# A change to a kernel

A Trainium2 kernel in raw Bass. Each change is traced through the code before it is run; then its result is given, and at the end why.

## The inputs

The reference program's inputs, by name, type and shape:

~~~text
x: float32 [4096, 128]
adj: float32 [4096, 4096]
L0_gnn_d_list: float32 [3, 4096]
L0_gnn_weight: float32 [128, 128]
L0_gnn_filt: float32 [3, 4096]
L0_gnn_bias: float32 [128]
L1_gnn_t: float32 [1]
L1_gnn_alpha: float32 [1]
L1_gnn_W: float32 [128, 128]
L1_gnn_b: float32 [128]
L2_gnn_W1: float32 [128, 128]
L2_gnn_b1: float32 [128]
L2_gnn_W2: float32 [128, 128]
L2_gnn_b2: float32 [128]
L3_gnn_W: float32 [128, 256]
L3_gnn_b: float32 [128]
~~~

## The kernel

This version passes the check below. Parts that the changes do not touch are left out, as marked.

~~~python
from contextlib import ExitStack
import concourse.bass as bass
from concourse import mybir
F32 = mybir.dt.float32
F16 = mybir.dt.float16
BF16 = mybir.dt.bfloat16
U32 = mybir.dt.uint32
ALU = mybir.AluOpType
ACT = mybir.ActivationFunctionType
AXX = mybir.AxisListType.X
P = 128
CHUNK = 512
TPC = CHUNK // P
KEPT = 7
UNIT = 5
STORES = [(0, 3), (3, 5)]
LAG = 4
ROW_PIECES = 2
X_PARTS = 4
TOP = 4
WIDE = 4
WIDE5 = 6
REGION_TILES = 5
TILE_SLOTS = 8
LATE_ORDER = [4, 3, 2, 0, 1]
NEAR_BANKS = 3
LAST = 5
X3_BUFFERS = 3
WIDE_AT = {8: 0, 9: 1, 11: 2, 12: 7, 14: 3, **{i: i - 8 for i in range(16, 32)}}
FIRST_NEAR = 5
SUMS_AHEAD = 4
FINISH_AT = {(6, 0): 0, (6, 9): 1, (6, 18): 2, (6, 27): 3, (7, 4): 4, (7, 13): 5, (7, 22): 6}
RESIDUAL_AT = {(0, 2): [0], (0, 3): [1], (0, 4): [2], (1, 1): [3], **{(c, 3): [c + 3] for c in range(1, 5)}}
PROJECT4_AT = {(4, 6): 1, (4, 15): 2, (4, 26): 3, (5, 12): 4, (6, 12): 5, (7, 12): 6}
WIDE_REST = [4, 5, 6, 24, 25, 26, 27, 28, 29, 30, 31]
LATE_AT = {25: 0, 27: 1, 29: 2}
A_SCALE = 64.0
Z_SCALE = 16.0
Y_SCALE = {-1: 256.0, 0: 16.0, 1: 128.0, 2: 512.0, 3: 512.0, 4: 128.0}
OPERAND = [0, 1, 0, 1, 1, 0]
def gnn_kernel(nc, x, adj, d_list, w0, filt, bias0, alpha, w1, b1, wz, bz, w2, b2, w3, b3, out):
    N, D = x.shape
    JD = d_list.shape[0]
    KT = N // P
    NCH = N // CHUNK
    NAT_UNITS = KT // TPC
    XT_PART = KT // X_PARTS
    UPC = (KT - KEPT) // UNIT
    assert D == P and UPC * UNIT + KEPT == KT and NCH % 2 == 0
    at_dram = nc.dram_tensor("at_scratch", [NCH, UPC, P, UNIT * 2 * CHUNK], F16).ap()
    x_dram = [None, nc.dram_tensor("x1_scratch", [N, D], F32).ap(), nc.dram_tensor("x2_scratch", [N, D], F32).ap(),
              nc.dram_tensor("x3_scratch", [N, D], F32).ap()]
    x_dram[0] = x
    y_dram = nc.dram_tensor("y_scratch", [N, D], F32).ap()
    part_dram = nc.dram_tensor("part_scratch", [NCH, P, CHUNK], F32).ap()
    with ExitStack() as ctx:
        def sb(name, shape, dt):
            return ctx.enter_context(nc.sbuf_tensor(name, shape, dt))
        def ps(name, shape, dt=F32):
            return ctx.enter_context(nc.psum_tensor(name, shape, dt))
        def sem(name):
            return ctx.enter_context(nc.semaphore(name))
# ... lines 63 to 66 left out
        ring = [region[:, s * slot_elems:(s + 1) * slot_elems].rearrange("p (k h n) -> p k h n", k=UNIT, h=2)
                for s in range(UPC)]
# ... lines 69 to 78 left out
        def chunk_buffer(s):
            at = (REGION_TILES + s) * tile_elems
            return region[:, at:at + tile_elems].bitcast(F32).rearrange("p (t f) -> p t f", t=TPC)
# ... lines 82 to 87 left out
        def res_rows(half, c0, chunks):
            held = yop[0][:, half, c0 * TPC:(c0 + chunks) * TPC, :].rearrange("p t f -> p (t f)")
            return held.bitcast(F32).rearrange("p (c t f) -> p c t f", c=chunks, t=TPC // 2)
# ... lines 91 to 135 left out
        S = bias[3][:, :].rearrange("p (t r) -> p t r", r=TOP)
        def idx8(i):
            return idx_homes[i // idx_tiles].bitcast(U32).rearrange("p (t r) -> p t r", r=8)[:, i % idx_tiles, :]
# ... lines 139 to 144 left out
        def sq_bank(par):
            return pt[3][:, :].bitcast(BF16)[0:3, par * CHUNK:(par + 1) * CHUNK]
# ... lines 147 to 151 left out
        def late_acc(p, c):
            if p == 4:
                return wide[c] if c < WIDE else pt[c % 2][:, :]
            return wide5[c] if c < len(wide5) else wide[c - len(wide5)]
# ... lines 156 to 164 left out
        unit_loaded = [sem(f"unit_loaded{s}") for s in range(UPC)]
        unit_used = sem("unit_used")
        acc_full, hT_ready, nat_full, nat_read = sem("acc_full"), sem("hT_ready"), sem("nat_full"), sem("nat_read")
# ... lines 168 to 170 left out
        xout_ready, xout_stored = sem("xout_ready"), sem("xout_stored")
# ... lines 172 to 184 left out
        late_loaded_unit = [sem(f"late_loaded_unit{s}") for s in range(UPC)]
        late_used = sem("late_used")
        res_loaded = sem("res_loaded")
        gath_used, x3_used = sem("gath_used"), sem("x3_used")
        x3_loaded = [sem(f"x3_loaded{t}") for t in range(X3_BUFFERS)]
        gath_loaded = [sem(f"gath_loaded{t}") for t in range(TPC)]
        def nth(passes, p, c):
            return passes.index(p) * NCH + c + 1
        ALL = [0, 1, 2, 3, 4, 5]
        XT = [2, 3, 4, 5]
        XTS = [2, 4, 5]
        XIN = [1, 2, 4, 5]
        XINL = [1, 2]
        YOP = [0, 1, 2, "y", 4]
        def early_tiles(c):
            return max(0, (c - 1) * TPC)
        UNITS1 = [(c, u, max(0, early_tiles(c) - KEPT - u * UNIT)) for c in range(NCH) for u in range(UPC)
                  if KEPT + (u + 1) * UNIT > early_tiles(c)]
        def units1(u):
            return [unit for unit in UNITS1 if unit[1] == u]
        def used1(k):
            return sum(1 for unit in UNITS1[:k + 1] if unit[1] < UPC - 1)
        LATE = ([(4, c, u) for c in range(WIDE, NCH) for u in range(UPC)]
                + [(5, c, u) for u in range(UPC) for c in range(WIDE5)]
                + [(5, c, u) for c in range(WIDE5, NCH) for u in range(UPC)])
        LATE_SLOTS = [LATE_ORDER[k % UPC] for k in range(len(LATE))]
        def ends_chunk(k):
            p, c, u = LATE[k]
            return u == UPC - 1 and not (p == 5 and c < WIDE5)
        def late_released(k):
            if ends_chunk(k):
                return acc_full, nth(ALL, *LATE[k][:2])
            return late_used, sum(1 for before in range(k + 1) if not ends_chunk(before))
        def late_loads(k):
            return LATE_SLOTS[:k + 1].count(LATE_SLOTS[k])
        def each_chunk(eng, body, unrolled=2):
            for c in range(unrolled):
                body(c, c % 2, c // 2)
            with eng.Fori(unrolled // 2, NCH // 2) as pair:
                body(pair * 2, 0, pair)
                body(pair * 2 + 1, 1, pair)
        def first(c):
            return isinstance(c, int) and c == 0
        def rows(t, c):
            return t[bass.ds(c * CHUNK, CHUNK), :].rearrange("(t p) f -> p t f", p=P)
        def per_row(v, c):
            return v[:, bass.ds(c * TPC, TPC)].unsqueeze(2).to_broadcast([P, TPC, D])
        def over_tiles(v):
            return v[:, :].unsqueeze(1).to_broadcast([P, TPC, D])
        PARAM_LOADS = [(t_nat[:, 0, :], w1), (t_nat[:, 1:3, :], w3.rearrange("o (h f) -> o h f", h=2)),
# ... lines 235 to 239 left out
        PARAMS = len(PARAM_LOADS)
        block = ctx.enter_context(nc.Block())
        @block.sync
        def _(sp):
            def load_natural(c, par, m):
                for u in range(NAT_UNITS):
                    s = u % 4
                    if not (isinstance(c, int) and c == 0 and u < 4):
                        before = c * NAT_UNITS + (u - 4) + 1
                        sp.wait_ge(tr_done, before * TPC)
                        sp.nop(nofuse=True)
                        sp.wait_ge(rows_summed_dve, before * ROW_PIECES)
                        sp.nop(nofuse=True)
                        sp.wait_ge(rows_summed_act, before * ROW_PIECES)
                    sp.dma_start(nat[s], adj[bass.ds(c * CHUNK, CHUNK), u * CHUNK:(u + 1) * CHUNK]
                                 .rearrange("(t p) k -> p t k", p=P)).then_inc(nat_loaded[s], 16)
                    if first(c) and u < X_PARTS:
                        q = slice(u * XT_PART, (u + 1) * XT_PART)
                        sp.dma_start(x0[:, q, :], x.rearrange("(t p) f -> p t f", p=P)[:, q, :]
                                     ).then_inc(x0_loaded[u], 16)
            each_chunk(sp, load_natural)
            def early_slot(u):
                done = (NCH - 1) * NAT_UNITS + min(6 + u, NAT_UNITS)
                sp.wait_ge(tr_done, done * TPC)
                sp.wait_ge(rows_summed_dve, done * ROW_PIECES)
                sp.wait_ge(rows_summed_act, done * ROW_PIECES)
                if u == UPC - 2:
                    sp.wait_ge(stage_used, NCH * (UPC - 1))
                if u == UPC - 1:
                    sp.wait_ge(acc_full, NCH)
                for s in range(2):
                    units = NCH * UPC // 2 if u >= UPC - 2 + s else (UPC + 1 - s) // 2
                    for part in range(len(STORES)):
                        sp.wait_ge(stage_stored[s][part], 16 * units)
            for k, (c, u, k0) in enumerate(UNITS1):
                if c == 0:
                    early_slot(u)
                else:
                    before = max(b for b in range(k) if UNITS1[b][1] == u)
                    if u == UPC - 1:
                        sp.wait_ge(acc_full, nth(ALL, 1, UNITS1[before][0]))
                    else:
                        sp.wait_ge(unit_used, used1(before))
                sp.dma_start(ring[u][:, k0:, :, :].rearrange("p k h n -> p (k h n)"),
                             at_dram[c, u, :, k0 * 2 * CHUNK:]).then_inc(unit_loaded[u], 16)
            def stream(p):
                def units(c, par, m):
                    for u in range(UPC):
                        if u == UPC - 1:
                            sp.wait_ge(acc_full, p * NCH + c)
                        elif p == 2 and first(c):
                            sp.wait_ge(unit_used, used1(UNITS1.index(units1(u)[-1])))
                        else:
                            sp.wait_ge(unit_used, used1(len(UNITS1)) + ((p - 2) * NCH + c - 1) * (UPC - 1) + u + 1)
                        sp.dma_start(ring[u].rearrange("p k h n -> p (k h n)"),
                                     at_dram[bass.ds(c, 1), u, :, :].rearrange("c p n -> (c p) n")
                                     ).then_inc(unit_loaded[u], 16)
                each_chunk(sp, units)
            stream(2)
            stream(3)
            sp.wait_ge(acc_full, 4 * NCH)
            def load_late(k):
                p, c, u = LATE[k]
                slot = LATE_SLOTS[k]
                if slot in LATE_SLOTS[:k]:
                    sp.wait_ge(*late_released(max(b for b in range(k) if LATE_SLOTS[b] == slot)))
                sp.dma_start(ring[slot].rearrange("p k h n -> p (k h n)"), at_dram[c, u, :, :]
                             ).then_inc(late_loaded_unit[slot], 16)
            for kt in range(KEPT, KT):
                u, k = divmod(kt - KEPT, UNIT)
                for c in range(WIDE):
                    n = (kt - KEPT) * WIDE + c
# ... lines 312 to 318 left out
                if kt in LATE_AT:
                    sp.wait_ge(near_used, KT - 1 if LATE_AT[kt] == 0 else KT)
                    load_late(LATE_AT[kt])
            sp.wait_ge(acc_full, nth(ALL, 4, WIDE - 1))
            sp.wait_ge(yop_ready, nth(YOP, "y", NCH - 1))
            sp.wait_ge(xT_full, nth(XT, 4, NCH - 1))
# ... lines 325 to 329 left out
        def _(pool):
# ... lines 331 to 341 left out
            def store_units(c, par, m):
                for u in range(UPC):
                    s = (par * UPC + u) % 2
                    for part, (k0, k1) in enumerate(STORES):
                        pool.wait_ge(low_done, c * KT + KEPT + u * UNIT + k1)
                        pool.nop(nofuse=True)
                        cols = slice(k0 * 2 * CHUNK, k1 * 2 * CHUNK)
                        pool.dma_start(at_dram[bass.ds(c, 1), u, :, cols].rearrange("c p n -> (c p) n"),
                                       stage_flat[s][:, cols]).then_inc(stage_stored[s][part], 16)
            each_chunk(pool, store_units)
            def load_xin(p, source, c, first):
                if not first:
                    pool.wait_ge(xin_free, nth(XIN, p, c) - 1)
                pool.nop(nofuse=True)
                pool.dma_start(xin[:, :, :], rows(source, c)).then_inc(xin_loaded, 16)
            def residual_pass(p, source):
                if p > 1:
                    pool.wait_ge(xout_stored, 16 * nth(XIN, p, -1))
                each_chunk(pool, lambda c, par, m: load_xin(p, source, c, p == 1 and isinstance(c, int) and c == 0))
            for c in range(NCH):
                if c == 2:
                    pool.wait_ge(part_stored, 16 * (NCH - 2))
                if c > 2:
                    pool.wait_ge(hT_ready, nth(ALL, 1, c - 1))
                if c >= 2:
                    pool.dma_start(xT[:, :], part_dram[c, :, :]).then_inc(part_loaded, 16)
                load_xin(1, x_dram[0], c, c == 0)
            residual_pass(2, x_dram[1])
            pool.wait_ge(xout_stored, 16 * nth(XIN, 2, NCH - 1))
            for dst, src in [(w2_sb[:, :], w2), (bias[4][:, :], b2.partition_broadcast(P)),
                             (bias[5][:, :], b3.partition_broadcast(P))]:
                pool.dma_start(dst, src).then_inc(late_loaded, 16)
            def load_x2(g):
                pool.dma_start(x2_in[g % 2], rows(x_dram[2], g)).then_inc(x2_loaded[g % 2], 16)
            pool.wait_ge(acc_full, 4 * NCH)
            load_x2(0)
            load_x2(1)
            steps = [0]
            def step(ins):
                steps[0] = steps[0] + 1
                ins.then_inc(chain_pool, 1)
                pool.wait_ge(chain_pool, steps[0])
            def distances(g_tiles, g):
                pool.wait_ge(near_used, (g + 1) * TPC)
                step(nc.gpsimd.tensor_scalar(S[:, g_tiles, :], top8[:, g_tiles, 0:TOP], -2.0 / (Z_SCALE * Z_SCALE), None,
                                             ALU.mult))
                step(nc.gpsimd.tensor_tensor(S[:, g_tiles, :], S[:, g_tiles, :],
                                             sq[:, g_tiles].unsqueeze(2).to_broadcast([P, TPC, TOP]), ALU.add))
                nc.gpsimd.tensor_scalar(S[:, g_tiles, :], S[:, g_tiles, :], 0.0, None, ALU.max).then_inc(d2_ready, 1)
            def degree_sums(g_tiles, g):
                pool.wait_ge(S_ready, 2 * g + 2)
                step(nc.gpsimd.tensor_tensor(droot[:, g_tiles], rs[:, g_tiles], S[:, g_tiles, 0], ALU.add))
                for r in range(1, TOP):
                    last = nc.gpsimd.tensor_tensor(droot[:, g_tiles], droot[:, g_tiles], S[:, g_tiles, r], ALU.add)
                    if r < TOP - 1:
                        step(last)
                last.then_inc(deg_ready, 1)
            def scales(g_tiles, g):
                pool.wait_ge(dinv_ready, g + 1)
                nc.gpsimd.tensor_tensor(S[:, g_tiles, :], S[:, g_tiles, :], dinv2[:, g_tiles].unsqueeze(2)
                                        .to_broadcast([P, TPC, TOP]), ALU.mult).then_inc(S_scaled, 1)
            def low_y(g_tiles, g):
                pool.wait_ge(yhi_ready, g + 1)
                pool.wait_ge(xT_full, nth(XT, 4, g))
                x2 = x2_in[g % 2]
                for t in range(TPC):
                    kt = g * TPC + t
                    last = nc.gpsimd.tensor_scalar(x2[:, t, :], x2[:, t, :], dinv2y[:, kt:kt + 1], None, ALU.mult)
                step(last)
                nc.gpsimd.tensor_tensor(yop[1][:, 1, g_tiles, :], x2, yop[1][:, 0, g_tiles, :], ALU.subtract
                                        ).then_inc(yop_ready, 1)
# ... lines 413 to 436 left out
            pool.wait_ge(gath_used, NCH * TPC)
            pool.wait_ge(xout_stored, 16 * nth(XIN, 4, NCH - 1))
            for c in range(NCH):
                if c >= X3_BUFFERS:
                    pool.wait_ge(x3_used, c - X3_BUFFERS + 1)
                pool.dma_start(gath[c % X3_BUFFERS], rows(x_dram[3], c)).then_inc(x3_loaded[c % X3_BUFFERS], 16)
        def act_epilogue(act, p, c, par):
            n = nth(ALL, p, c)
            if p in (2, 5):
                act.wait_ge(xT_full, nth(XT, p, c))
                if not (p == 2 and isinstance(c, int) and c == 0):
                    act.wait_ge(nat_full, n - 1)
                act.wait_ge(hT_ready, n - 1)
                turned = late_turn if p == 5 else pxT
                nc.scalar.activation(xT[:, :], turned[:, :], ACT.Copy,
                                     scale=one_alpha[:, 0:1] if p == 2 else 1.0).then_inc(xT_ready, 1)
            if p in (0, 3, 4, 5) or (p == 1 and isinstance(c, int) and c < 2):
                act.wait_ge(acc_full, n)
                if not (p == 0 and isinstance(c, int) and c == 0):
                    act.wait_ge(nat_full, n - 1)
                nc.scalar.activation(hT[:, :], late_acc(p, c) if p >= 4 else acc[par][:, :], ACT.Copy,
                                     scale=1.0 / (A_SCALE * Y_SCALE[p - 1])).then_inc(hT_ready, 1)
            if p in (1, 2, 5):
                act_finish(act, p, c)
        def act_finish(act, p, c):
            act.wait_ge(var_ready, nth(XIN, p, c))
            nc.scalar.activation(std[:, :], mv[:, :, 1], ACT.Sqrt, bias=eps_ln[:, 0:1]).then_inc(std_ready, 1)
            target = {1: x_dram[1], 2: x_dram[2], 4: x_dram[3], 5: out}[p]
            act.wait_ge(xout_ready, nth(XIN, p, c))
            act.nop(nofuse=True)
            act.dma_start(rows(target, c), xout[:, :, :]).then_inc(xout_stored, 16)
        @block.scalar
        def _(act):
# ... lines 470 to 472 left out
            def split_high(c, par, m):
                for kt in range(KT):
# ... lines 475 to 478 left out
                    else:
                        u = (kt - KEPT) // UNIT
                        s = (par * UPC + u) % 2
                        if (kt - KEPT) % UNIT == 0 and not (isinstance(c, int) and c * UPC + u < 2):
                            if u == 1:
                                act.wait_ge(acc_full, c)
                            else:
                                act.wait_ge(stage_used, c * (UPC - 1) + u - 1 if u > 1 else c * (UPC - 1))
                        for part, (k0, k1) in enumerate(STORES):
                            if (kt - KEPT) % UNIT == k0 and not (isinstance(c, int) and c * UPC + u < 2):
                                act.wait_ge(stage_stored[s][part], 16 * (m * UPC + (par * UPC + u) // 2))
                        dst = stage[s][:, (kt - KEPT) % UNIT, 0, :]
                    nc.scalar.activation(dst, pt[kt % 4][:, :], ACT.Copy, scale=A_SCALE).then_inc(high_done, 1)
                    if kt % 2 == 1:
                        u, t = divmod(kt, TPC)
                        n = c * NAT_UNITS * ROW_PIECES + u * ROW_PIECES + t // 2
                        if t == 1:
                            act.wait_ge(nat_loaded[u % 4], 16 * (c * 2 + u // 4 + 1))
                        if kt == 1 and not (isinstance(c, int) and c < 2):
                            act.wait_ge(rows_closed, c - 1)
                        if not (first(c) and u == 0):
                            act.wait_ge(rows_summed_act, n - 1)
                        discard = (xin, xout)[t // 2][:, :, :].rearrange("p t f -> p (t f)").bitcast(BF16)
                        nc.scalar.activation(discard[:, 0:CHUNK], nat[u % 4][:, t, :], ACT.Copy,
                                             accum_out=rs_part[par][:, u, t:t + 1]).then_inc(rows_summed_act, 1)
                    if kt == 7 and not first(c):
                        act_epilogue(act, 0, c - 1, 1 - par)
                    if kt == KT - 2 and not (isinstance(c, int) and c < 2):
                        act.wait_ge(part_full, c - 1)
                        if not isinstance(c, int) or c > 2:
                            act.wait_ge(part_stored, 16 * (c - 2))
                        nc.scalar.activation(xT[:, :], pxT[:, :], ACT.Copy, scale=1.0 / (A_SCALE * Y_SCALE[0])
                                             ).then_inc(part_ready, 1)
                        act.wait_ge(part_ready, c - 1)
                        act.dma_start(part_dram[bass.ds(c, 1), :, :].rearrange("c p n -> (c p) n"), xT[:, :]
                                      ).then_inc(part_stored, 16)
            each_chunk(act, split_high, 4)
            act_epilogue(act, 0, NCH - 1, 1)
            act.wait_ge(deg_ready, 1)
            nc.scalar.activation(droot[:, :], rs[:, :], ACT.Sqrt).then_inc(root_ready, 1)
            for p in (1, 2):
                each_chunk(act, lambda c, par, m, p=p: act_epilogue(act, p, c, par))
            def copy_squares(c, par):
                act.wait_ge(sqT_full, c + 1)
                nc.scalar.activation(sqT[0:3, bass.ds(c * CHUNK, CHUNK)], sq_bank(par), ACT.Copy).then_inc(sqT_ready, 1)
            def third(c, par, m):
                act_epilogue(act, 3, c, par)
                copy_squares(c, par)
            def copy_near(i, columns):
                for j in columns:
                    n = i * NCH + j
                    act.wait_ge(near_full, n + 1)
                    nc.scalar.activation(near[i % 2][:, j * CHUNK:(j + 1) * CHUNK], pt[n % NEAR_BANKS][:, :],
                                         ACT.Copy).then_inc(near_copied, 1)
# ... lines 533 to 542 left out
            def weights(g):
                tiles_g = slice(g * TPC, (g + 1) * TPC)
                act.wait_ge(d2_ready, g + 1)
                nc.scalar.activation(S[:, tiles_g, :], S[:, tiles_g, :], ACT.Sqrt, bias=eps_d2[:, 0:1]).then_inc(S_ready, 1)
                act.wait_ge(S_ready, 2 * g + 1)
                nc.scalar.activation(S[:, tiles_g, :], S[:, tiles_g, :], ACT.Exp, scale=-0.5).then_inc(S_ready, 1)
            def degrees(g):
                tiles_g = slice(g * TPC, (g + 1) * TPC)
                act.wait_ge(deg_ready, g + 2)
                nc.scalar.activation(droot[:, tiles_g], droot[:, tiles_g], ACT.Sqrt).then_inc(root_ready, 1)
            def turned_x2(g):
                act.wait_ge(xT_full, nth(XT, 4, g))
                if g > 0:
                    act.wait_ge(yw_full, g)
                nc.scalar.activation(xT[:, :], late_turn[:, :], ACT.Copy).then_inc(xT_ready, 1)
            def high_y(g):
                act.wait_ge(dinv_ready, g + 1)
                act.wait_ge(x2_loaded[g % 2], 16 * (g // 2 + 1))
                for t in range(TPC):
                    kt = g * TPC + t
                    last = nc.scalar.activation(yop[1][:, 0, kt, :], x2_in[g % 2][:, t, :], ACT.Copy,
                                                scale=dinv2y[:, kt:kt + 1])
                last.then_inc(yhi_ready, 1)
            def scale_yw(g):
                act.wait_ge(yw_full, g + 1)
                if g >= 2:
                    act.wait_ge(y_stored[g % 2], 16 * (g // 2))
                for t in range(TPC):
                    kt = g * TPC + t
                    last = nc.scalar.activation(yw[g % 2][:, t, :], util_nat[:, t, :], ACT.Copy,
                                                scale=dinv2[:, kt:kt + 1])
                last.then_inc(yw_ready, 1)
# ... lines 575 to 597 left out
            for c in range(NCH):
                act_epilogue(act, 5, c, None)
            act.wait_ge(xout_stored, 16 * nth(XIN, 5, NCH - 1))
        @block.vector
        def _(dve):
            count = [0]
            def step(ins):
                count[0] = count[0] + 1
                ins.then_inc(chain_dve, 1)
                dve.wait_ge(chain_dve, count[0])
            steps_of = {}
            start_of = {}
            def counted(kind, c, body):
                if isinstance(c, int) and c == 0:
                    start_of[kind] = count[0]
                else:
                    count[0] = c * steps_of[kind] + start_of[kind]
                before = count[0]
                body()
                if isinstance(c, int) and c == 0:
                    steps_of[kind] = count[0] - before
            def close(kind, chunks=NCH):
                count[0] = start_of[kind] + chunks * steps_of[kind]
            def split(p, src, c):
                buf = yop[OPERAND[p + 1]]
                hi, lo = buf[:, 0, bass.ds(c * TPC, TPC), :], buf[:, 1, bass.ds(c * TPC, TPC), :]
                step(nc.vector.tensor_scalar(hi, src, Y_SCALE[p], None, ALU.mult))
                nc.vector.scalar_tensor_tensor(lo, src, Y_SCALE[p], hi, ALU.mult, ALU.subtract).then_inc(yop_ready, 1)
            def layernorm(p, c):
                for t in range(TPC):
# ... lines 628 to 632 left out
                last.then_inc(var_ready, 1)
                dve.wait_ge(std_ready, nth(XIN, p, c))
                step(nc.vector.reciprocal(rstd[:, :], std[:, :]))
                if not (p == 1 and isinstance(c, int) and c == 0):
                    dve.wait_ge(xout_stored, 16 * (nth(XIN, p, c) - 1))
                for t in range(TPC):
                    last = nc.vector.tensor_scalar(xout[:, t, :], t_nat[:, t, :], mv[:, t, 0:1], rstd[:, t:t + 1],
                                                   ALU.subtract, ALU.mult)
                last.then_inc(xout_ready, 1)
                dve.wait_ge(xout_ready, nth(XIN, p, c))
            def residual_bias():
                dve.wait_ge(res_loaded, 16 * TPC)
                for half in range(2):
                    held = res_rows(half, 0, NCH).rearrange("p c t f -> p (c t) f")
                    step(nc.vector.tensor_tensor(held, held, bias[4][:, :].unsqueeze(1).to_broadcast([P, 2 * NCH, D]), ALU.add))
            def residual(c):
                dve.wait_ge(nat_full, nth(ALL, 4, c))
                for t in range(TPC):
                    half, within = divmod(t, TPC // 2)
                    held = res_rows(half, c, 1)[:, 0, within, :]
                    last = nc.vector.scalar_tensor_tensor(held, late_nat[:, t, :],
                                                          dinv2[:, c * TPC + t:c * TPC + t + 1], held, ALU.mult, ALU.add)
                last.then_inc(nat_read, 1)
            def mix_tile(c, t):
                dve.wait_ge(gath_loaded[t], 16 * TOP * (c + 1))
                step(nc.vector.tensor_tensor(gath[t], gath[t], S[:, c * TPC + t, :].unsqueeze(2)
                                             .to_broadcast([P, TOP, D]), ALU.mult))
                nc.vector.tensor_reduce(t_nat[:, t, :], gath[t].rearrange("p r f -> p f r"), AXX, ALU.add
                                        ).then_inc(gath_used, 1)
            def close_mix(c):
                dve.wait_ge(gath_used, (c + 1) * TPC)
                dve.wait_ge(nat_read, nth(ALL, 4, c))
                for half in range(2):
                    tiles_h = slice(half * TPC // 2, (half + 1) * TPC // 2)
                    last = nc.vector.tensor_tensor(t_nat[:, tiles_h, :], t_nat[:, tiles_h, :], res_rows(half, c, 1)[:, 0, :, :],
                                                   ALU.add)
                step(last)
                layernorm(4, c)
                split(4, xout[:, :, :], c)
            def epilogue(p, c, par):
                n = nth(ALL, p, c)
                if p == 2:
                    dve.wait_ge(xT_ready, nth(XTS, p, c))
                    dve.wait_ge(acc_full, n)
                    dve.wait_ge(nat_full, n - 1)
                    nc.vector.scalar_tensor_tensor(hT[:, :], acc[par][:, :], alpha_acc[:, 0:1], xT[:, :], ALU.mult,
                                                   ALU.add).then_inc(hT_ready, 1)
                if p == 1 and not (isinstance(c, int) and c < 2):
                    dve.wait_ge(part_loaded, 16 * (c - 1))
                    dve.wait_ge(acc_full, n)
                    dve.wait_ge(nat_full, n - 1)
                    nc.vector.scalar_tensor_tensor(hT[:, :], acc[par][:, :], 1.0 / (A_SCALE * Y_SCALE[0]), xT[:, :],
# ... lines 685 to 710 left out
                if p == 3:
                    if isinstance(c, int) and c == 0:
                        dve.wait_ge(xout_stored, 16 * nth(XIN, 2, NCH - 1))
                    else:
                        dve.wait_ge(xT_full, nth(XT, 3, c) - 1)
# ... lines 716 to 743 left out
            def y0_part(q):
                tiles_q = slice(q * XT_PART, (q + 1) * XT_PART)
                dve.wait_ge(x0_loaded[q], 16)
                step(nc.vector.tensor_scalar(yop[0][:, 0, tiles_q, :], x0[:, tiles_q, :], Y_SCALE[-1], None, ALU.mult))
                nc.vector.scalar_tensor_tensor(yop[0][:, 1, tiles_q, :], x0[:, tiles_q, :], Y_SCALE[-1],
                                               yop[0][:, 0, tiles_q, :], ALU.mult, ALU.subtract).then_inc(y0_ready, 1)
            def setup_products():
                for loaded in par_loaded:
                    dve.wait_ge(loaded, 16 * PARAMS // 2)
                step(nc.vector.tensor_tensor(hT[0:rows_j, P:2 * P], hT[0:rows_j, 0:P], hT[0:rows_j, P:2 * P], ALU.mult))
                step(nc.vector.tensor_tensor(hT[0:rows_j, 0:P], hT[0:rows_j, 0:P], hT[0:rows_j, P:2 * P], ALU.mult))
                dve.sem_inc(setup_dve, 1)
                nc.vector.tensor_scalar(one_alpha[:, :], alpha_c[:, :], -1.0, 1.0, ALU.mult, ALU.add).then_inc(setup_dve, 1)
                nc.vector.tensor_scalar(alpha_acc[:, :], alpha_c[:, :], 1.0 / (A_SCALE * Y_SCALE[1]), None,
                                        ALU.mult).then_inc(setup_dve, 1)
            def setup_copies():
                dve.wait_ge(setup_pe, 2)
                nc.vector.tensor_copy(wT[:, :, :], pxT[:, 0:3 * D].rearrange("p (w f) -> p w f", w=3)).then_inc(setup_dve, 1)
                nc.vector.tensor_reduce(scale[:, :], setup_rows.rearrange("p (j t) -> p t j", j=JD), AXX,
                                        ALU.add).then_inc(setup_dve, 1)
                dve.wait_ge(setup_dve, SETUP_DVE)
            y0_part(0)
            def scale_projected(c):
                dve.wait_ge(nat_full, nth(ALL, 0, c))
                nc.vector.tensor_tensor(t_nat[:, :, :], pnat[:, :, :], per_row(scale, c), ALU.mult).then_inc(nat_read, 1)
            def split_projected(c):
                dve.wait_ge(nat_read, nth(ALL, 0, c))
                split(0, t_nat[:, :, :], c)
            def split_low(c, par, m):
# ... lines 773 to 817 left out
            def epilogues(p):
                each_chunk(dve, lambda c, par, m: counted(p, c, lambda: epilogue(p, c, par)))
                close(p)
# ... lines 821 to 824 left out
            def search(i):
                dve.wait_ge(near_copied, (i + 1) * NCH)
                step(nc.vector.max(top8[:, i, :], near[i % 2]))
                nc.vector.max_index(idx8(i), top8[:, i, :], near[i % 2]).then_inc(near_used, 1)
            def inverse(g):
                g_tiles = slice(g * TPC, (g + 1) * TPC)
                dve.wait_ge(root_ready, g + 2)
                step(nc.vector.reciprocal(dinv2[:, g_tiles], droot[:, g_tiles]))
                nc.vector.tensor_scalar(dinv2y[:, g_tiles], dinv2[:, g_tiles], Y_SCALE[3], None, ALU.mult
                                        ).then_inc(dinv_ready, 1)
# ... lines 835 to 853 left out
        def pe_turn(pe, p, c, x3=None):
# ... lines 855 to 885 left out
            last.then_inc(xT_full, 1)
        def pe_project(pe, p, c):
            n = nth(ALL, p, c)
            pe.wait_ge(hT_ready, n)
            if p == 5:
                pe.wait_ge(xT_ready, nth(XTS, 5, c))
            if not (p == 0 and first(c)):
                pe.wait_ge(nat_read, n - 1)
            into = late_nat if p >= 4 else pnat[:, :, :]
            for t in range(TPC):
                h = hT[:, t * P:(t + 1) * P]
                if p == 1:
                    last = nc.tensor.transpose(into[:, t, :], h, ident[:, :])
                elif p == 5:
                    nc.tensor.matmul(into[:, t, :], xT[:, t * P:(t + 1) * P], wT[:, 1, :], start=True, stop=False)
                    last = nc.tensor.matmul(into[:, t, :], h, wT[:, 2, :], start=False, stop=True)
                else:
                    w = {0: w0_sb[:, :], 2: wT[:, 0, :], 3: wz_sb[:, :], 4: w2_sb[:, :]}[p]
                    last = nc.tensor.matmul(into[:, t, :], h, w, start=True, stop=True)
            last.then_inc(nat_full, 1)
        def pe_project_x2(pe, g):
            pe.wait_ge(xT_ready, nth(XTS, 4, g))
            for t in range(TPC):
                last = nc.tensor.matmul(util_nat[:, t, :], xT[:, t * P:(t + 1) * P], w2_sb[:, :], start=True, stop=True)
            last.then_inc(yw_full, 1)
        def pe_squares(pe, c, par):
            pe.wait_ge(sq_ready, c + 1)
            if not (isinstance(c, int) and c < 2):
                pe.wait_ge(sqT_ready, c - 1)
            for t in range(TPC):
                last = nc.tensor.transpose(sq_bank(par)[:, t * P:(t + 1) * P], sq_parts[par][:, t, :], ident16)
            last.then_inc(sqT_full, 1)
        TURN_AT = {2: 2, 3: 20}
        PROJECT_AT = {0: 11, 1: 4, 2: 10, 3: 3}
        SQUARES_AT = 26
        def pe_epilogue_at(pe, kt, p, c):
            if TURN_AT.get(p) == kt:
                pe_turn(pe, p, c)
            if PROJECT_AT[p] == kt:
                pe_project(pe, p, c)
        def products(p, into, kt, high, low, first_tile=0, last_tile=KT - 1):
            y = yop[OPERAND[p]]
            nc.tensor.matmul(into, y[:, 0, kt, :], high, start=(kt == first_tile), stop=False)
            nc.tensor.matmul(into, y[:, 0, kt, :], low, start=False, stop=False)
            return nc.tensor.matmul(into, y[:, 1, kt, :], high, start=False, stop=(kt == last_tile))
        @block.tensor
        def _(pe):
            pe.wait_ge(ident_made, 3)
            rows_j = JD * KT
            def setup_transposes():
                for loaded in par_loaded:
                    pe.wait_ge(loaded, 16 * PARAMS // 2)
                for k in range(3):
                    last = nc.tensor.transpose(pxT[:, k * D:(k + 1) * D], t_nat[:, k, :], ident[:, :])
                last.then_inc(setup_pe, 1)
                pe.wait_ge(setup_dve, 3)
                nc.tensor.transpose(setup_rows, hT[0:rows_j, 0:P], ident[0:rows_j, 0:rows_j]).then_inc(setup_pe, 1)
            def stored(c, par, kt):
                if kt < KEPT:
                    return [kept[:, bass.ds(c, 1), kt, h, :].rearrange("p c n -> p (c n)") for h in range(2)]
                s = (par * UPC + (kt - KEPT) // UNIT) % 2
                return [stage[s][:, (kt - KEPT) % UNIT, h, :] for h in range(2)]
            def products_of(c, par, kt, between):
# ... lines 949 to 972 left out
                if kt == KT - 1:
                    last.then_inc(acc_full, 1)
                elif kt >= KEPT and (kt - KEPT) % UNIT == UNIT - 1:
                    last.then_inc(stage_used, 1)
            def transposing_chunk(c, par, m):
                for kt in range(KT):
# ... lines 979 to 983 left out
                    def turn(t):
                        ins = nc.tensor.transpose(pt[kt % 4][:, t * P:(t + 1) * P],
                                                  nat[u % 4][:, t, (kt % TPC) * P:(kt % TPC + 1) * P],
                                                  ident[:, :])
                        if t == TPC - 1:
                            ins.then_inc(tr_done, 1)
# ... lines 990 to 998 left out
                    if first(c) and kt == 20:
                        setup_transposes()
                    if not first(c):
                        pe_epilogue_at(pe, kt, 0, c - 1)
                if first(c):
                    pe.wait_ge(setup_dve, SETUP_DVE)
            for c in range(NCH):
                transposing_chunk(c, c % 2, c // 2)
            for kt in range(KT - LAG, KT):
                products_of(NCH - 1, 1, kt, lambda t: None)
            def product_pass(p, before):
                source = p - 1
                def chunk(c, par, m):
                    n = nth(ALL, p, c)
                    pe.wait_ge(hT_ready, n - 2)
                    for kt in range(KT):
                        if p == 1 and kt < early_tiles(c):
                            continue
                        start = early_tiles(c) if p == 1 else 0
                        if first(c) and kt % TPC == 0:
                            pe.wait_ge(yop_ready, nth(YOP, source, kt // TPC))
                        if kt < KEPT:
                            hi, lo = (kept[:, bass.ds(c, 1), kt, h, :].rearrange("p c n -> p (c n)") for h in range(2))
                        else:
                            u = (kt - KEPT) // UNIT
                            if p == 1 and (c, u, (kt - KEPT) % UNIT) in UNITS1:
                                pe.wait_ge(unit_loaded[u], 16 * (units1(u).index((c, u, (kt - KEPT) % UNIT)) + 1))
                            if p > 1 and (kt - KEPT) % UNIT == 0:
                                pe.wait_ge(unit_loaded[u], 16 * (len(units1(u)) + (p - 2) * NCH + c + 1))
                            hi, lo = (ring[u][:, (kt - KEPT) % UNIT, h, :] for h in range(2))
                        last = products(p, acc[par][:, :], kt, hi, lo, start)
                        if kt == KT - 1:
                            last.then_inc(acc_full, 1)
                        elif kt >= KEPT and (kt - KEPT) % UNIT == UNIT - 1:
                            last.then_inc(unit_used, 1)
                        if not first(c):
                            pe_epilogue_at(pe, kt - start, p, c - 1)
                            if p == 3 and kt == SQUARES_AT:
                                pe_squares(pe, c - 1, 1 - par)
                        else:
                            pe_epilogue_at(pe, kt, before, NCH - 1)
                if p == 1:
                    for c in range(NCH):
                        chunk(c, c % 2, c // 2)
                else:
                    each_chunk(pe, chunk)
            product_pass(1, 0)
            product_pass(2, 1)
            product_pass(3, 2)
            def closeness(i, columns):
                zh, zl = (zT[:, h, i * P:(i + 1) * P] for h in range(2))
                for j in columns:
                    n = i * NCH + j
                    cols = slice(j * CHUNK, (j + 1) * CHUNK)
                    into = pt[n % NEAR_BANKS][:, :]
                    if n >= NEAR_BANKS:
                        pe.wait_ge(near_copied, n - NEAR_BANKS + 1)
                    nc.tensor.matmul(into, zh, zT[:, 0, cols], start=True, stop=False)
                    nc.tensor.matmul(into, zh, zT[:, 1, cols], start=False, stop=False)
                    nc.tensor.matmul(into, zl, zT[:, 0, cols], start=False, stop=False)
                    nc.tensor.matmul(into, ones3[:, :], sqT[:, cols], start=False, stop=True).then_inc(near_full, 1)
            pe.wait_ge(zT_read, NCH - 1)
            pe.wait_ge(sqT_ready, NCH - 1)
# ... lines 1062 to 1072 left out
            def wide_products(kt):
                pe.wait_ge(yop_ready, nth(YOP, "y", kt // TPC))
                for c in range(WIDE):
# ... lines 1076 to 1082 left out
                    if kt == KT - 1:
                        last.then_inc(acc_full, 1)
                    elif kt >= KEPT:
                        last.then_inc(tile_used, 1)
# ... lines 1087 to 1104 left out
            def chunk_columns(p, c, kts, last_tile=KT - 1):
                for kt in kts:
                    if kt < KEPT:
                        hi, lo = (kept[:, c, kt, h, :] for h in range(2))
                    else:
# ... lines 1110 to 1112 left out
                        if within == 0:
                            pe.wait_ge(late_loaded_unit[slot], 16 * late_loads(k))
                        hi, lo = (ring[slot][:, within, h, :] for h in range(2))
                    last = products(p, late_acc(p, c), kt, hi, lo, 0, last_tile)
# ... lines 1117 to 1119 left out
            for c in range(WIDE, NCH):
                if c - 2 >= WIDE:
                    pe.wait_ge(hT_ready, nth(ALL, 4, c - 2))
                for kt in range(KT):
                    last = chunk_columns(4, c, [kt])
                    if (c, kt) in PROJECT4_AT:
                        pe_project(pe, 4, PROJECT4_AT[c, kt])
                last.then_inc(acc_full, 1)
            def bank_left(c):
                if c < len(wide5):
                    return nth(ALL, 4, c if c < WIDE else c + NCH - len(wide5))
                return nth(ALL, 5, c - len(wide5))
            def kept_column(kt):
                pe.wait_ge(yop_ready, nth(YOP, 4, kt // TPC))
                for c in range(WIDE5):
                    if kt == 0:
                        pe.wait_ge(hT_ready, bank_left(c))
                    last = chunk_columns(5, c, [kt], KEPT - 1)
                return last
            def unit_columns(u, c):
                kts = range(KEPT + u * UNIT, KEPT + (u + 1) * UNIT)
                pe.wait_ge(yop_ready, nth(YOP, 4, kts[-1] // TPC))
                chunk_columns(5, c, kts, KEPT - 1)
# ... lines 1143 to 1151 left out
            for c in range(WIDE5):
                chunk_columns(5, c, KEPT5[UPC], KEPT - 1).then_inc(acc_full, 1)
            def finish_chunk(c):
                pe_project(pe, 5, c)
                if c + 1 < NCH:
                    pe_turn(pe, 5, c + 1, ((c + 1) % X3_BUFFERS, (c + 1) // X3_BUFFERS + 1))
            for c in range(WIDE5, NCH):
                for kt in range(KT):
# ... lines 1160 to 1162 left out
                    if (c, kt) in FINISH_AT:
                        finish_chunk(FINISH_AT[c, kt])
                last.then_inc(acc_full, 1)
            pe_project(pe, 5, NCH - 1)
LATE_PARAMS = 3
SETUP_DVE = 5
_INS = ["x", "adj", "L0_gnn_d_list", "L0_gnn_weight", "L0_gnn_filt", "L0_gnn_bias", "L1_gnn_alpha", "L1_gnn_W",
        "L1_gnn_b", "L2_gnn_W1", "L2_gnn_b1", "L2_gnn_W2", "L2_gnn_b2", "L3_gnn_W", "L3_gnn_b"]
def kernel(**inputs):
# ... lines 1172 to 1176 left out
    for name in _INS:
        a = np.ascontiguousarray(inputs[name])
        arrays[f"in_{name}"] = a
        args.append(nc.dram_tensor(f"in_{name}", a.shape, mybir.dt.from_np(a.dtype), kind="ExternalInput").ap())
    out = nc.dram_tensor("out_x", inputs["x"].shape, F32, kind="ExternalOutput").ap()
# ... lines 1182 to 1185 left out
~~~

## The check

Each version is built for the chip and then run in the instruction-level simulator with its race detector on. The run must end, and the outputs must be finite and agree with the reference within bounds. A version can fail by a data race, a semaphore race, a deadlock, NaN or inf, wrong values, a read of memory that it has not written, or a refusal by the build. The simulator fills memory that was never written with NaN and refuses most reads of bytes that still belong to an earlier tile.

## Change 1, to the kernel above

~~~diff
--- before.py
+++ after.py
@@ -29,6 +29,8 @@
 WIDE_AT = {8: 0, 9: 1, 11: 2, 12: 7, 14: 3, **{i: i - 8 for i in range(16, 32)}}
 FIRST_NEAR = 5
 SUMS_AHEAD = 4
+LATEST_EARLY = 5
+LAST_SLOT1 = 1
 FINISH_AT = {(6, 0): 0, (6, 9): 1, (6, 18): 2, (6, 27): 3, (7, 4): 4, (7, 13): 5, (7, 22): 6}
 RESIDUAL_AT = {(0, 2): [0], (0, 3): [1], (0, 4): [2], (1, 1): [3], **{(c, 3): [c + 3] for c in range(1, 5)}}
 PROJECT4_AT = {(4, 6): 1, (4, 15): 2, (4, 26): 3, (5, 12): 4, (6, 12): 5, (7, 12): 6}
@@ -197,11 +199,16 @@
         XINL = [1, 2]
         YOP = [0, 1, 2, "y", 4]
         def early_tiles(c):
-            return max(0, (c - 1) * TPC)
+            return c * TPC if c >= LATEST_EARLY else max(0, (c - 1) * TPC)
         UNITS1 = [(c, u, max(0, early_tiles(c) - KEPT - u * UNIT)) for c in range(NCH) for u in range(UPC)
                   if KEPT + (u + 1) * UNIT > early_tiles(c)]
-        def units1(u):
-            return [unit for unit in UNITS1 if unit[1] == u]
+        def slot1(c, u):
+            return LAST_SLOT1 if (c, u) == (NCH - 1, UPC - 1) else u
+        def units1(slot):
+            return [unit for unit in UNITS1 if slot1(*unit[:2]) == slot]
+        def released1(k):
+            c, u = UNITS1[k][:2]
+            return (acc_full, nth(ALL, 1, c)) if u == UPC - 1 else (unit_used, used1(k))
         def used1(k):
             return sum(1 for unit in UNITS1[:k + 1] if unit[1] < UPC - 1)
         LATE = ([(4, c, u) for c in range(WIDE, NCH) for u in range(UPC)]
@@ -272,23 +279,23 @@
                     for part in range(len(STORES)):
                         sp.wait_ge(stage_stored[s][part], 16 * units)
             for k, (c, u, k0) in enumerate(UNITS1):
+                slot = slot1(c, u)
                 if c == 0:
                     early_slot(u)
                 else:
-                    before = max(b for b in range(k) if UNITS1[b][1] == u)
-                    if u == UPC - 1:
-                        sp.wait_ge(acc_full, nth(ALL, 1, UNITS1[before][0]))
-                    else:
-                        sp.wait_ge(unit_used, used1(before))
-                sp.dma_start(ring[u][:, k0:, :, :].rearrange("p k h n -> p (k h n)"),
-                             at_dram[c, u, :, k0 * 2 * CHUNK:]).then_inc(unit_loaded[u], 16)
+                    sp.wait_ge(*released1(UNITS1.index([b for b in units1(slot) if b < (c, u)][-1])))
+                sp.dma_start(ring[slot][:, k0:, :, :].rearrange("p k h n -> p (k h n)"),
+                             at_dram[c, u, :, k0 * 2 * CHUNK:]).then_inc(unit_loaded[slot], 16)
             def stream(p):
                 def units(c, par, m):
-                    for u in range(UPC):
-                        if u == UPC - 1:
+                    order = range(UPC)
+                    if p == 2 and first(c):
+                        order = sorted(order, key=lambda u: (UNITS1.index(units1(u)[-1]), u))
+                    for u in order:
+                        if p == 2 and first(c):
+                            sp.wait_ge(*released1(UNITS1.index(units1(u)[-1])))
+                        elif u == UPC - 1:
                             sp.wait_ge(acc_full, p * NCH + c)
-                        elif p == 2 and first(c):
-                            sp.wait_ge(unit_used, used1(UNITS1.index(units1(u)[-1])))
                         else:
                             sp.wait_ge(unit_used, used1(len(UNITS1)) + ((p - 2) * NCH + c - 1) * (UPC - 1) + u + 1)
                         sp.dma_start(ring[u].rearrange("p k h n -> p (k h n)"),
@@ -354,10 +361,10 @@
                     pool.wait_ge(xin_free, nth(XIN, p, c) - 1)
                 pool.nop(nofuse=True)
                 pool.dma_start(xin[:, :, :], rows(source, c)).then_inc(xin_loaded, 16)
-            def residual_pass(p, source):
-                if p > 1:
-                    pool.wait_ge(xout_stored, 16 * nth(XIN, p, -1))
-                each_chunk(pool, lambda c, par, m: load_xin(p, source, c, p == 1 and isinstance(c, int) and c == 0))
+            def residual_chunk(c, par, m):
+                if isinstance(c, int):
+                    pool.wait_ge(xout_stored, 16 * (nth(XIN, 1, 0) if c == 0 else nth(XIN, 1, NCH - 1)))
+                load_xin(2, x_dram[1], c, False)
             for c in range(NCH):
                 if c == 2:
                     pool.wait_ge(part_stored, 16 * (NCH - 2))
@@ -366,7 +373,7 @@
                 if c >= 2:
                     pool.dma_start(xT[:, :], part_dram[c, :, :]).then_inc(part_loaded, 16)
                 load_xin(1, x_dram[0], c, c == 0)
-            residual_pass(2, x_dram[1])
+            each_chunk(pool, residual_chunk)
             pool.wait_ge(xout_stored, 16 * nth(XIN, 2, NCH - 1))
             for dst, src in [(w2_sb[:, :], w2), (bias[4][:, :], b2.partition_broadcast(P)),
                              (bias[5][:, :], b3.partition_broadcast(P))]:
@@ -503,7 +510,7 @@
                                              accum_out=rs_part[par][:, u, t:t + 1]).then_inc(rows_summed_act, 1)
                     if kt == 7 and not first(c):
                         act_epilogue(act, 0, c - 1, 1 - par)
-                    if kt == KT - 2 and not (isinstance(c, int) and c < 2):
+                    if kt == KT - 1 and not (isinstance(c, int) and c < 2):
                         act.wait_ge(part_full, c - 1)
                         if not isinstance(c, int) or c > 2:
                             act.wait_ge(part_stored, 16 * (c - 2))
@@ -1021,17 +1028,21 @@
                             hi, lo = (kept[:, bass.ds(c, 1), kt, h, :].rearrange("p c n -> p (c n)") for h in range(2))
                         else:
                             u = (kt - KEPT) // UNIT
+                            slot = slot1(c, u) if p == 1 else u
                             if p == 1 and (c, u, (kt - KEPT) % UNIT) in UNITS1:
-                                pe.wait_ge(unit_loaded[u], 16 * (units1(u).index((c, u, (kt - KEPT) % UNIT)) + 1))
+                                pe.wait_ge(unit_loaded[slot],
+                                           16 * (units1(slot).index((c, u, (kt - KEPT) % UNIT)) + 1))
                             if p > 1 and (kt - KEPT) % UNIT == 0:
                                 pe.wait_ge(unit_loaded[u], 16 * (len(units1(u)) + (p - 2) * NCH + c + 1))
-                            hi, lo = (ring[u][:, (kt - KEPT) % UNIT, h, :] for h in range(2))
+                            hi, lo = (ring[slot][:, (kt - KEPT) % UNIT, h, :] for h in range(2))
                         last = products(p, acc[par][:, :], kt, hi, lo, start)
                         if kt == KT - 1:
                             last.then_inc(acc_full, 1)
                         elif kt >= KEPT and (kt - KEPT) % UNIT == UNIT - 1:
                             last.then_inc(unit_used, 1)
                         if not first(c):
+                            if p == 1 and kt == KT - 1 and kt - start < PROJECT_AT[p]:
+                                pe_project(pe, p, c - 1)
                             pe_epilogue_at(pe, kt - start, p, c - 1)
                             if p == 3 and kt == SQUARES_AT:
                                 pe_squares(pe, c - 1, 1 - par)
~~~

### Trace

1. Hunks in order.
 - The constants add LATEST_EARLY = 5 and LAST_SLOT1 = 1.
 - `early_tiles` grows for c >= 5, which shortens UNITS1. `slot1`, `units1(slot)` and `released1` are new and touch the ring slots and unit_loaded, unit_used and acc_full.
 - The sync loader of pass 1 and `stream(2)` use slots, and the first chunk of pass 2 gets a new order.
 - Pool loses `residual_pass` and gains `residual_chunk`, touching xin and xout_stored.
 - The partial-sum copy on the scalar queue moves from KT-2 to KT-1, touching pxT, xT, part_full, part_ready and part_stored.
 - The PE pass-1 chunk reads `ring[slot]`, and an extra `pe_project` is added at kt == KT-1.

2. Sizes. FINISH_AT reaches chunk 7, so NCH is 8, KT is 32 and UPC is (32-7)/5 = 5. Units cover tiles 7-11, 12-16, 17-21, 22-26 and 27-31. early_tiles is now 0, 0, 4, 8, 12, 20, 24, 28; the last three were 16, 20, 24. UNITS1 by chunk:
 - c0, c1 and c2: u0..u4, k0 = 0.
 - c3: u0 with k0 = 1, then u1..u4.
 - c4: u1..u4, k0 = 0.
 - c5: (5,2,3), u3, u4.
 - c6: (6,3,2), (6,4,0).
 - c7: only (7,4,1), in slot 1.

3. Does unit_used still match `used1`? PE increments it at kt = 11, 16, 21, 26 when kt >= start. For c3 that is all four, c4 gives 16, 21, 26, c5 gives 21, 26, c6 gives 26 and c7 none. UNITS1 with u < 4 holds 4, 3, 2, 1, 0 there. The counts agree trip by trip.

4. Which load precedes (7,4) in slot 1? `units1(1)` is u1 of c0..c4 and then (7,4,1). The comparison `b < (c, u)` of a 3-tuple against its own 2-tuple prefix is false, since the longer tuple is greater, so `[-1]` gives (4,1,0). `released1` gives unit_used at its count, which PE raises on the last product of tile 16 in chunk 4. No later chunk of pass 1 reads slot 1 as unit 1, because c5 starts at tile 20. The overwrite is ordered after the reads.

5. What does PE read for c7? At kt = 28, u = 4 and within = 1, so (7,4,1) is in UNITS1 and the wait is unit_loaded[1] >= 16*(5+1) = 96. Slot 1 has had loads for c0..c4 plus this one, which is 96. The DMA writes `ring[1][:, 1:]` from `at_dram[7, 4, :, 1024:]`, and within = 1..4 are read. Row 0 of the slot is stale and unread. For c5, kt = 20 gives u2, within 3; for c6, kt = 24 gives u3, within 2. Both match their k0.

6. Could two loads on unit_loaded[1] be in flight together? The (7,4) load waits for PE products that themselves waited for the (4,1) load in full, so 80 is reached first. The Trainium skill warns that two DMAs in flight on one semaphore can satisfy a wait early; this chain excludes that.

7. First chunk of pass 2. Last units per slot: (3,0,1), (7,4,1), (5,2,3), (6,3,2), (6,4,0). The sorted order is 0, 2, 3, 4, 1. Slots 0, 2 and 3 wait on unit_used, slot 4 on acc_full 8+7 = 15, and slot 1 on acc_full 16. Slot 4 may be overwritten while chunk 7 runs, but chunk 7 reads slot 1. PE expects `len(units1(u)) + 1` loads: 5, 7, 6, 7 and 8 for u0..u4, as issued. Chunk 1 then waits at used1(all)+u+1, and acc_full 17 for u4. PE in pass 2 needs slot 1 at tile 12, and its load depends only on pass 1 finishing, so no cycle forms.

8. Is at_dram stored in time for the loads? `early_slot(3)` and `early_slot(4)` wait for all 20 units of both stage buffers, and they precede every c >= 1 load on the sync queue. That closes it.

9. Pool residual loads. For c = 0 the wait is xout_stored >= 16*nth(XIN,1,0) = 16, for c = 1 it is 128, and the Fori chunks follow. Could 16 be reached by parts of two stores? The second store needs xout_ready 2, and the vector queue waits `xout_stored, 16 * (nth(XIN, p, c) - 1)` = 16 before writing xout again. So 16 means the first store has landed, and rows 0-511 of x1 are complete. `load_xin(2, ...)` also waits xin_free >= 8. The later chunks are behind 128. No call to `residual_pass` remains in the printed lines.

10. Does the scalar copy at KT-1 fit? For c = 7 tile 27 is the last early tile, and with LAG 4 its product falls in PE step 31, so part_full should rise there. The scalar copy of tile 31 comes first on its queue and then the wait on part_full. PE step 31 needs pt[3], freed by tile 27's copies, already behind. For c = 6 the group ends at step 27. xT is rewritten only after part_stored 16*(c-2), and its own store waits part_ready c-1. The PE side of pxT reuse is in left-out lines (products_of, transposing_chunk); a PE wait for part_ready at the next chunk's tile 0 would be met, since the scalar copy needs nothing from that chunk.

11. Is yop[1] ready for the newly early tiles? For c = 5, tiles 16..19 are chunk 4's rows and their products fall in steps 20..23. hT for chunk 4 is made after scalar kt = 7, `PROJECT_AT[0]` is 11, and the vector split follows at a step in left-out split_low. The wait on yop_ready lies in left-out products_of. For c = 7, tile 24 falls at step 28, so the slack beyond step 11 grows. A wait per group of tiles serves; one for all early tiles at tile 0 would block. Those lines are not printed, so this remains a risk, with no failure shown.

12. The extra projection. `PROJECT_AT[1]` is 4. For c = 5, 6 the start is 20, 24, so kt 24, 28 project (1,4), (1,5). For c = 7, kt - start ends at 3, so the normal call never fires, and the added one fires at kt = 31 because 3 < 4. It fires once, for chunk 6 only. It waits hT_ready 15, which the vector queue produces from acc_full 15, part_loaded 80 and nat_full 14 (projected in c = 6). nat_read 14 belongs to chunk 5. hT(1,7) then needs nat_full 15, given here, and pass 2's first chunk waits hT_ready 15 and projects chunk 7 at kt = 4. The chain is acyclic.

13. acc bank for c = 7: PE waits hT_ready 14, so chunk 5, the earlier user of acc[1], has been read. `start` is taken at tile 28, so the group opens with a clear. The partial for tiles 0..27 comes from part_dram via part_loaded 96; pool waits part_stored 96, meaning all six stores, before the first read.

14. Weighing. Slot, semaphore and projection counts all close, and no new operand or engine combination appears. The riskiest new access is the early use of chunk c-1's rows in yop[1], whose wait is unprinted; among printed ones it is slot 1's reuse, closed by `sp.wait_ge(*released1(...))` and the wait at 96. If something fails, it would most likely be a race or a deadlock around yop_ready. The forecast is a pass.

Verdict before the run: it passes the check (chance of passing: 80 in 100).

### Result

The version passed the check. It also gave the right result on a Trainium2 chip.

## Why change 1 passed

A near version deadlocked:

~~~text
DeadlockException: Deadlock detected!
simulate(): machine quiescent with 6 timeline(s) still parked — deadlock:
  Core 0: PE waits for ACT, ACT waits for DVE, DVE waits for PE.
  The program has branches, so an instruction said to be still to come may never run.
  Core 0: PE is stuck at I-9816 (EventSemaphore, just before kernel.py:905): hT_ready (Sem133) is 15 and must be >= 16. ACT I-3308 (Activation, kernel.py:464) would add 1, but comes 44 instructions after I-3213, where ACT is stuck; 29 more instructions would add to it.
[cut]
~~~

From that version to this one:

~~~diff
--- before.py
+++ after.py
@@ -1042,4 +1042,6 @@
                             last.then_inc(unit_used, 1)
                         if not first(c):
+                            if p == 1 and kt == KT - 1 and kt - start < PROJECT_AT[p]:
+                                pe_project(pe, p, c - 1)
                             pe_epilogue_at(pe, kt - start, p, c - 1)
                             if p == 3 and kt == SQUARES_AT:
~~~

The easiest place to break is the projection of chunk 6 in pass 1. With `early_tiles(7)` = 28, chunk 7 runs only tiles 28 to 31, so `kt - start` goes from 0 to 3 and never equals `PROJECT_AT[1]`, which is 4. `pe_epilogue_at` therefore never projects chunk 6. The added `if p == 1 and kt == KT - 1 and kt - start < PROJECT_AT[p]` issues `pe_project(pe, p, c - 1)` at tile 31, once. Chunks 5 and 6 reach differences 11 and 7, so they keep the normal call.

The near version lacks only those two lines. Its PE goes on to pass 2 and, at tile 4, projects chunk 7 with `pe.wait_ge(hT_ready, n)`, n = 16. The message shows that wait with `hT_ready` at 15. The sixteenth increment is the vector engine's for chunk 7, behind `dve.wait_ge(nat_full, n - 1)` = 15, which only chunk 6's missing projection would raise. ACT likely waits in `act_finish` for chunk 6's `var_ready`. The message gives the cycle PE, ACT, DVE; the exact DVE wait is cut off. The ACT instruction it names is only a later possible adder. The deciding rule comes from the code: a call keyed to one loop index is lost when the loop is shorter.

The trace in hindsight. The forecast was right. Step 12 decided it: it found that the normal call never fires for chunk 7, that the added one fires once, and that chunk 7's hT needs `nat_full` 15.

Step 7 is false in its counts: "5, 7, 6, 7 and 8 for u0..u4". `units1` has 4, 6, 6, 7 and 7 entries, since slot 2 is loaded for chunks 0 to 5 and slot 3 for chunks 0 to 6, so PE expects 5, 7, 7, 8 and 8. The loads issued match, so the conclusion stands. Step 8 holds for `early_slot(4)` alone: `early_slot(3)` waits for 20 units of stage buffer 0 but only `(UPC + 1 - s) // 2` = 2 of buffer 1. Since `early_slot(4)` also precedes every c >= 1 load, that conclusion stands too.

Steps 10 and 11 rested partly on left-out lines for pxT reuse and the `yop_ready` wait. The pass settles those doubts for the simulator's check; the chip gave the right result.

To carry over. When a change shortens a loop whose body issues other work at fixed iteration offsets, check for each trip that every offset is still reached, and follow the semaphore counts that the lost call would have raised.
